# A change to a kernel

A Trainium2 kernel in raw Bass. Each change is traced through the code before it is run; then its result is given, and at the end why.

## The kernel

This version passes the check below.

~~~python
from contextlib import ExitStack
import concourse.bass as bass
from concourse import mybir
P = 128
F32 = mybir.dt.float32
F32R = mybir.dt.float32r
BF16 = mybir.dt.bfloat16
I32 = mybir.dt.int32
U32 = mybir.dt.uint32
ALU = mybir.AluOpType
ACT = mybir.ActivationFunctionType
LANG_BIAS = 5.0
SCALING0 = 32.0 / 16.0
WARM = 6
def two_block_kernel(nc, x, adapter_id, adapter_list, language_id, w, aw, b0, a1, b1, out, *, tokens_per_batch,
                     experts, rank, adapters):
    _, NB, K, TB = x.shape
    D = K * P
    AWN = aw.shape[2]
    H = experts * rank
    TILES = TB // P
    BPG = P // rank
    GT = BPG * tokens_per_batch
    GPB = TB // GT
    NG = NB * GPB
    CW = 32
    CT = P // CW
    BPT = CW // rank
    NT = BPT * tokens_per_batch
    assert H == P and GPB == 2 and K == 4 and TILES == 4 and TILES // 2 * AWN <= 512
    SLOTS = 2 * GPB
    with ExitStack() as ctx:
        def sb(name, shape, dt=F32):
            return ctx.enter_context(nc.sbuf_tensor(name, shape, dt))
        def psum(name):
            return ctx.enter_context(nc.psum_tensor(name, [P, 512], F32))
        def sem(name):
            return ctx.enter_context(nc.semaphore(name))
        xs = sb("xs", [P, NB, K, TB])
        x_hi, x_lo = sb("x_hi", [P, 2, K, TB], F32R), sb("x_lo", [P, 2, K, TB], F32R)
        ws = sb("ws", [P, K, K, P])
        w_hi, w_lo = sb("w_hi", [P, K, K, P], F32R), sb("w_lo", [P, K, K, P], F32R)
        aws = sb("aws", [P, K, AWN])
        b0s = sb("b0s", [P, D])
        b0_hi, b0_lo = sb("b0_hi", [P, D], F32R), sb("b0_lo", [P, D], F32R)
        rows = sb("rows", [P, SLOTS, D])
        b1s = sb("b1s", [P, NG, BPG * rank, K])
        a1_hi, a1_lo = sb("a1_hi", [P, SLOTS, D], F32R), sb("a1_lo", [P, SLOTS, D], F32R)
        logits = sb("logits", [P, TILES, experts])
        top = sb("top", [P, TILES, 8])
        top_at = sb("top_at", [P, TILES, 8], U32)
        gap = sb("gap", [P, TILES])
        gap_exp = sb("gap_exp", [P, TILES])
        denom = sb("denom", [P, TILES])
        inv = sb("inv", [P, TILES])
        weight = sb("weight", [P, TILES, 2])
        picked = sb("picked", [P, TILES, 2, experts])
        picked_w = sb("picked_w", [P, TILES, 2, experts])
        gate = sb("gate", [P, TILES, experts])
        gated = sb("gated", [P, TILES, H])
        gt_hi, gt_lo = sb("gt_hi", [P, TB], F32R), sb("gt_lo", [P, TB], F32R)
        down = sb("down", [P, GPB, GT])
        down_hi, down_lo = sb("down_hi", [P, SLOTS, GT], F32R), sb("down_lo", [P, SLOTS, GT], F32R)
        zeros = sb("zeros", [P, 512], BF16)
        table_warm = sb("table_warm", [P, 1])
        ident = sb("ident", [P, P])
        own_batch = sb("own_batch", [P, BPG])
        expert_no = sb("expert_no", [P, experts])
        part_no = sb("part_no", [P, 1], I32)
        rank_no = sb("rank_no", [P, 1], I32)
        adapter_ids = sb("adapter_ids", [P, NG], I32)
        adapter_row = sb("adapter_row", [1, NG * BPG], I32)
        row_wrap = sb("row_wrap", [1, NG * BPG], I32)
        row_wrapped = sb("row_wrapped", [1, NG * BPG], I32)
        row_clamped = sb("row_clamped", [1, NG * BPG], I32)
        wrap = sb("wrap", [P, NG], I32)
        wrapped = sb("wrapped", [P, NG], I32)
        clamped = sb("clamped", [P, NG], I32)
        row_at = sb("row_at", [P, NG], I32)
        language_ids = sb("language_ids", [P, NB, TILES], I32)
        is_language = sb("is_language", [P, NB, TILES, experts])
        bias = sb("bias", [P, NB, TILES, experts])
        main = [psum(f"main{i}") for i in range(4)]
        aw_ps = [psum(f"aw_ps{i}") for i in range(2)]
        side = [psum(f"side{i}") for i in range(2)]
        adapter_loaded, language_loaded = sem("adapter_loaded"), sem("language_loaded")
        x0_loaded = [sem(f"x0_loaded{c}") for c in range(K)]
        x_loaded = [None] + [sem(f"x_loaded{t}") for t in range(1, NB)]
        w_loaded = [sem(f"w_loaded{c}") for c in range(K)]
        aw_loaded = [sem("aw_loaded0"), sem("aw_loaded_rest")]
        b0_loaded = sem("b0_loaded")
        rows_loaded = [sem(f"rows_loaded{g}") for g in range(NG)]
        b1_loaded = [sem(f"b1_loaded{g}") for g in range(NG)]
        stored = sem("stored")
        const_step, const_ready = sem("const_step"), sem("const_ready")
        x_lo_ready, a1_lo_ready, w_lo_ready = sem("x_lo_ready"), sem("a1_lo_ready"), sem("w_lo_ready")
        w_hi_ready, b0_hi_ready = sem("w_hi_ready"), sem("b0_hi_ready")
        x_hi_ready, a1_hi_ready = sem("x_hi_ready"), sem("a1_hi_ready")
        gt_hi_ready, down_hi_ready = sem("gt_hi_ready"), sem("down_hi_ready")
        exp_ready = sem("exp_ready")
        zeros_ready, w0_hi_ready, w0_lo_ready = sem("zeros_ready"), sem("w0_hi_ready"), sem("w0_lo_ready")
        b0_lo_ready = sem("b0_lo_ready")
        x0_lo_ready, x1_ready = sem("x0_lo_ready"), sem("x1_ready")
        gt_lo_ready = sem("gt_lo_ready")
        down_ready, down_lo_ready = sem("down_ready"), sem("down_lo_ready")
        gap_ready, gated_ready = sem("gap_ready"), sem("gated_ready")
        x2_ready, row_at_ready, row_clamped_ready = sem("x2_ready"), sem("row_at_ready"), sem("row_clamped_ready")
        vector_step = sem("vector_step")
        aw_done, base_done, lora_done = sem("aw_done"), sem("base_done"), sem("lora_done")
        gt_done, down_done, up_done = sem("gt_done"), sem("down_done"), sem("up_done")
        up_banks = [main[1:] + side[:1]] * (NB - 2) + [main[1:] + aw_ps[:1]]
        last_banks = main + side + aw_ps
        def h_parts(u):
            if u == 0:
                banks, n = [side[1], side[0]] + aw_ps, 1
            else:
                banks, n = aw_ps, TILES // 2
            return [(slice(i * n, (i + 1) * n), bank[:, 0:n * AWN].rearrange("p (j n) -> p j n", j=n))
                    for i, bank in enumerate(banks)]
        block = ctx.enter_context(nc.Block())
        @block.sync
        def _(sp):
            for c in range(K):
                sp.dma_start(xs[:, 0, c, :], x[:, 0, c, :]).then_inc(x0_loaded[c], 16)
            sp.dma_start(ws[:, 0], w[:, 0]).then_inc(w_loaded[0], 16)
            sp.dma_start(ws[:, 1], w[:, 1]).then_inc(w_loaded[1], 16)
            sp.dma_start(adapter_ids[:], adapter_id).then_inc(adapter_loaded, 16)
            sp.dma_start(adapter_row[:], adapter_list).then_inc(adapter_loaded, 16)
            sp.dma_start(language_ids[:], language_id.rearrange("p (t j) -> p t j", t=NB)).then_inc(language_loaded, 16)
            sp.dma_start(ws[:, 2], w[:, 2]).then_inc(w_loaded[2], 16)
            sp.dma_start(b0s[:], b0).then_inc(b0_loaded, 16)
            sp.dma_start(ws[:, 3], w[:, 3]).then_inc(w_loaded[3], 16)
            sp.dma_start(xs[:, 1], x[:, 1]).then_inc(x_loaded[1], 16)
            def load_b1(g):
                _, ids = nc.values_load_multi_w_load_instructions(
                    row_clamped[0:1, g * BPG:(g + 1) * BPG], engines=[mybir.EngineType.SP], min_val=0,
                    max_val=adapters - 1, skip_runtime_bounds_check_because="VectorE clamped them")
                for b, adapter in enumerate(ids):
                    sp.dma_start(b1s[:, g, b * rank:(b + 1) * rank],
                                 b1[bass.ds(adapter, 1)].rearrange("a p (r k) -> p (a r) k", k=K))\
                      .then_inc(b1_loaded[g], 16)
            sp.wait_ge(row_clamped_ready, 1)
            for t in range(NB):
                for g in range(t * GPB, (t + 1) * GPB):
                    load_b1(g)
                if t + 2 < NB:
                    sp.dma_start(xs[:, t + 2], x[:, t + 2]).then_inc(x_loaded[t + 2], 16)
            for t in range(NB - 1):
                for c in range(K):
                    sp.wait_ge(x2_ready, t * K + c + 1)
                    sp.dma_start(out[:, t, c, :], xs[:, t, c, :]).then_inc(stored, 16)
            for s in range(GPB):
                n = slice(s * GT, (s + 1) * GT)
                for c in range(2, K + 1, 2):
                    sp.wait_ge(x2_ready, (NB - 1) * K + s * K + c)
                    sp.dma_start(out[:, NB - 1, c - 2:c, n], xs[:, NB - 1, c - 2:c, n]).then_inc(stored, 16)
            sp.wait_ge(stored, 16 * (K * (NB - 1) + GPB * K // 2))
        @block.gpsimd
        def _(pool):
            nc.gpsimd.iota(part_no[:], [[0, 1]], base=0, channel_multiplier=1).then_inc(const_ready, 1)
            nc.gpsimd.iota(expert_no[:], [[1, experts]], base=0, channel_multiplier=0,
                           allow_small_or_imprecise_dtypes=True).then_inc(const_ready, 1)
            nc.gpsimd.memset(ident[:], 0.0).then_inc(const_step, 1)
            nc.gpsimd.memset(own_batch[:], 1.0).then_inc(const_step, 1)
            pool.wait_ge(const_step, 2)
            nc.gpsimd.affine_select(out=ident[:], in_=ident[:], compare_op=ALU.not_equal, fill=1.0, base=0,
                                    pattern=[[-1, P]], channel_multiplier=1).then_inc(const_ready, 1)
            nc.gpsimd.affine_select(out=own_batch[:], in_=own_batch[:], compare_op=ALU.is_ge, fill=0.0, base=0,
                                    pattern=[[-rank, BPG]], channel_multiplier=1).then_inc(const_step, 1)
            pool.wait_ge(const_step, 3)
            nc.gpsimd.affine_select(out=own_batch[:], in_=own_batch[:], compare_op=ALU.is_ge, fill=0.0,
                                    base=rank - 1, pattern=[[rank, BPG]],
                                    channel_multiplier=-1).then_inc(const_ready, 1)
            def gather(g):
                if g >= SLOTS:
                    pool.wait_ge(a1_hi_ready, g - SLOTS + 1)
                    pool.wait_ge(a1_lo_ready, g - SLOTS + 1)
                nc.gpsimd.indirect_dma_start(
                    rows[:, g % SLOTS], None, a1,
                    bass.IndirectOffsetOnAxis(ap=row_at[:, g:g + 1], axis=0)).then_inc(rows_loaded[g], 16)
            def split_a1(g):
                pool.wait_ge(a1_hi_ready, g + 1)
                if g >= SLOTS:
                    pool.wait_ge(up_done, K * (g // GPB - 1))
                s = g % SLOTS
                nc.gpsimd.tensor_tensor(a1_lo[:, s], rows[:, s], a1_hi[:, s].bitcast(F32),
                                        ALU.subtract).then_inc(a1_lo_ready, 1)
            for c in range(1, K):
                pool.wait_ge(w_hi_ready, c)
                nc.gpsimd.tensor_tensor(w_lo[:, c], ws[:, c], w_hi[:, c].bitcast(F32),
                                        ALU.subtract).then_inc(w_lo_ready, 1)
            pool.wait_ge(row_at_ready, 1)
            for g in range(GPB):
                gather(g)
            for t in range(1, NB + 1):
                if t < NB:
                    for c in range(K):
                        pool.wait_ge(x_hi_ready, t * K + c + 1)
                        if t >= 2 and c == 0:
                            pool.wait_ge(base_done, (t - 1) * K)
                        nc.gpsimd.tensor_tensor(x_lo[:, t % 2, c], xs[:, t, c], x_hi[:, t % 2, c].bitcast(F32),
                                                ALU.subtract).then_inc(x_lo_ready, 1)
                if t == 1:
                    for g in range(GPB, SLOTS):
                        gather(g)
                for g in range((t - 1) * GPB, t * GPB):
                    split_a1(g)
                    if g >= 1 and g - 1 + SLOTS < NG:
                        gather(g - 1 + SLOTS)
        @block.scalar
        def _(act):
            act.dma_start(aws[:, 0], aw[:, 0]).then_inc(aw_loaded[0], 16)
            act.dma_start(aws[:, 1:], aw[:, 1:]).then_inc(aw_loaded[1], 16)
            act.wait_ge(zeros_ready, 1)
            nc.scalar.activation(table_warm[:], zeros[:, 0:1], ACT.Exp)
            def round_hi(dst, src, ready):
                nc.scalar.activation(dst, src, ACT.Copy).then_inc(ready, 1)
            def w_half(c):
                act.wait_ge(w_loaded[c], 16)
                round_hi(w_hi[:, c], ws[:, c], w_hi_ready)
            def x_half(t, c):
                if t == 0:
                    act.wait_ge(x0_loaded[c], 16)
                elif c == 0:
                    act.wait_ge(x_loaded[t], 16)
                    if t >= 2:
                        act.wait_ge(base_done, (t - 1) * K)
                round_hi(x_hi[:, t % 2, c], xs[:, t, c], x_hi_ready)
            def a1_half(g):
                act.wait_ge(rows_loaded[g], 16)
                if g >= SLOTS:
                    act.wait_ge(up_done, K * (g // GPB - 1))
                round_hi(a1_hi[:, g % SLOTS], rows[:, g % SLOTS], a1_hi_ready)
            def exp_gap(u):
                act.wait_ge(gap_ready, u + 1)
                nc.scalar.activation(gap_exp[:], gap[:], ACT.Exp).then_inc(exp_ready, 1)
            def gt_half(u):
                act.wait_ge(gt_done, u + 1)
                if u >= 1:
                    act.wait_ge(lora_done, u * K)
                round_hi(gt_hi[:], side[1][:], gt_hi_ready)
            def down_half(g):
                act.wait_ge(down_ready, g + 1)
                if g >= SLOTS:
                    act.wait_ge(up_done, K * (g // GPB - 1))
                round_hi(down_hi[:, g % SLOTS], down[:, g % GPB], down_hi_ready)
            for c in range(K):
                x_half(0, c)
            for c in range(1, K):
                w_half(c)
            act.wait_ge(b0_loaded, 16)
            round_hi(b0_hi[:], b0s[:], b0_hi_ready)
            exp_gap(0)
            for c in range(K):
                x_half(1, c)
            gt_half(0)
            for t in range(NB - 1):
                if t == 0:
                    for g in range(GPB):
                        a1_half(g)
                exp_gap(t + 1)
                for g in range(t * GPB, (t + 1) * GPB):
                    down_half(g)
                gt_half(t + 1)
                for g in range((t + 1) * GPB, (t + 2) * GPB):
                    a1_half(g)
                if t + 2 < NB:
                    for c in range(K):
                        x_half(t + 2, c)
            for g in range((NB - 1) * GPB, NG):
                down_half(g)
        @block.vector
        def _(dve):
            steps = [0]
            def then_wait(instruction):
                steps[0] += 1
                instruction.then_inc(vector_step, 1)
                dve.wait_ge(vector_step, steps[0])
            def split_lo(dst, src, hi, ready):
                nc.vector.tensor_tensor(dst, src, hi.bitcast(F32), ALU.subtract).then_inc(ready, 1)
            def top_two(u):
                dve.wait_ge(aw_done, u + 1)
                for j, h in h_parts(u):
                    last = nc.vector.tensor_tensor(logits[:, j], h[:, :, H:AWN], bias[:, u, j], ALU.add)
                then_wait(last)
                for j in range(TILES):
                    last = nc.vector.max(top[:, j], logits[:, j])
                then_wait(last)
                nc.vector.tensor_tensor(gap[:], top[:, :, 1], top[:, :, 0], ALU.subtract).then_inc(gap_ready, 1)
            def pick():
                for j in range(TILES):
                    last = nc.vector.max_index(top_at[:, j], top[:, j], logits[:, j])
                then_wait(last)
                then_wait(nc.vector.tensor_tensor(
                    picked[:], top_at[:, :, 0:2].unsqueeze(3).broadcast_to([P, TILES, 2, experts]),
                    expert_no[:].unsqueeze(1).unsqueeze(1).broadcast_to([P, TILES, 2, experts]), ALU.is_equal))
            def gate_h(u):
                dve.wait_ge(exp_ready, u + 1)
                then_wait(nc.vector.tensor_scalar(denom[:], gap_exp[:], 1.0, None, ALU.add))
                then_wait(nc.vector.reciprocal(inv[:], denom[:]))
                nc.vector.tensor_scalar(weight[:, :, 0], inv[:], SCALING0, None, ALU.mult)
                then_wait(nc.vector.scalar_tensor_tensor(weight[:, :, 1], gap_exp[:], SCALING0, inv[:],
                                                         ALU.mult, ALU.mult))
                then_wait(nc.vector.tensor_tensor(
                    picked_w[:], picked[:], weight[:].unsqueeze(3).broadcast_to([P, TILES, 2, experts]), ALU.mult))
                then_wait(nc.vector.tensor_tensor(gate[:], picked_w[:, :, 0], picked_w[:, :, 1], ALU.add))
                if u >= 1:
                    dve.wait_ge(gt_done, u)
                for j, h in h_parts(u):
                    last = nc.vector.tensor_tensor(
                        gated[:, j].rearrange("p j (e r) -> p j e r", e=experts),
                        h[:, :, 0:H].rearrange("p j (e r) -> p j e r", e=experts),
                        gate[:, j].unsqueeze(3).broadcast_to([P, j.stop - j.start, experts, rank]), ALU.mult)
                    if j.stop in (TILES // 2, TILES):
                        last.then_inc(gated_ready, 1)
            def add_x1(t, c):
                dve.wait_ge(lora_done, t * K + c + 1)
                nc.vector.tensor_tensor(xs[:, t, c], main[c][:], xs[:, t, c], ALU.add).then_inc(x1_ready, 1)
            def add_x1_last(s):
                n = slice(s * GT, (s + 1) * GT)
                dve.wait_ge(lora_done, NB * K)
                nc.vector.tensor_tensor(xs[:, NB - 1, K - 1, n], main[K - 1][:, n], xs[:, NB - 1, K - 1, n],
                                        ALU.add).then_inc(x1_ready, 1)
            def mask_down(g):
                dve.wait_ge(down_done, g + 1)
                spread = [P, CT, BPT, tokens_per_batch]
                nc.vector.tensor_tensor(
                    down[:, g % GPB].rearrange("p (j b n) -> p j b n", j=CT, b=BPT),
                    side[g % 2][:, 0:NT].rearrange("p (b n) -> p b n", b=BPT).unsqueeze(1).broadcast_to(spread),
                    own_batch[:].rearrange("p (j b) -> p j b", j=CT).unsqueeze(3).broadcast_to(spread),
                    ALU.mult).then_inc(down_ready, 1)
            def down_rest(g):
                dve.wait_ge(down_hi_ready, g + 1)
                split_lo(down_lo[:, g % SLOTS], down[:, g % GPB], down_hi[:, g % SLOTS], down_lo_ready)
            def gt_rest(u):
                dve.wait_ge(gt_hi_ready, u + 1)
                split_lo(gt_lo[:], side[1][:], gt_hi[:], gt_lo_ready)
            def add_x2_last(s, c):
                n = slice(s * GT, (s + 1) * GT)
                dve.wait_ge(up_done, (NB - 1) * K + s * K + c + 1)
                nc.vector.tensor_tensor(xs[:, NB - 1, c, n], last_banks[s * K + c][:, 0:GT], xs[:, NB - 1, c, n],
                                        ALU.add).then_inc(x2_ready, 1)
            def add_x2(t, c):
                dve.wait_ge(up_done, t * K + c + 1)
                nc.vector.tensor_tensor(xs[:, t, c], up_banks[t][c][:], xs[:, t, c],
                                        ALU.add).then_inc(x2_ready, 1)
            nc.vector.memset(zeros[:], 0.0).then_inc(zeros_ready, 1)
            for c in range(K):
                dve.wait_ge(x_hi_ready, c + 1)
                split_lo(x_lo[:, 0, c], xs[:, 0, c], x_hi[:, 0, c], x0_lo_ready)
            dve.wait_ge(w_loaded[0], 16)
            nc.vector.tensor_copy(w_hi[:, 0], ws[:, 0]).then_inc(w0_hi_ready, 1)
            dve.wait_ge(w0_hi_ready, 1)
            split_lo(w_lo[:, 0], ws[:, 0], w_hi[:, 0], w0_lo_ready)
            dve.wait_ge(const_ready, 2)
            dve.wait_ge(adapter_loaded, 32)
            then_wait(nc.vector.tensor_scalar(rank_no[:], part_no[:], rank - 1, None, ALU.bitwise_and))
            then_wait(nc.vector.tensor_scalar(wrap[:], adapter_ids[:], 0.0, float(adapters), ALU.is_lt, ALU.mult))
            then_wait(nc.vector.tensor_tensor(wrapped[:], wrap[:], adapter_ids[:], ALU.add))
            then_wait(nc.vector.tensor_scalar(clamped[:], wrapped[:], 0.0, float(adapters - 1), ALU.max, ALU.min))
            nc.vector.scalar_tensor_tensor(row_at[:], clamped[:], float(rank), rank_no[:].broadcast_to([P, NG]),
                                           ALU.mult, ALU.add).then_inc(row_at_ready, 1)
            then_wait(nc.vector.tensor_scalar(row_wrap[:], adapter_row[:], 0.0, float(adapters), ALU.is_lt, ALU.mult))
            then_wait(nc.vector.tensor_tensor(row_wrapped[:], row_wrap[:], adapter_row[:], ALU.add))
            nc.vector.tensor_scalar(row_clamped[:], row_wrapped[:], 0.0, float(adapters - 1), ALU.max,
                                    ALU.min).then_inc(row_clamped_ready, 1)
            dve.wait_ge(language_loaded, 16)
            then_wait(nc.vector.tensor_tensor(
                is_language[:].rearrange("p t j e -> p (t j) e"),
                language_ids[:].rearrange("p t j -> p (t j)").unsqueeze(2).broadcast_to([P, NB * TILES, experts]),
                expert_no[:].unsqueeze(1).broadcast_to([P, NB * TILES, experts]), ALU.is_equal))
            then_wait(nc.vector.tensor_scalar(bias[:], is_language[:], LANG_BIAS, None, ALU.mult))
            dve.wait_ge(b0_hi_ready, 1)
            split_lo(b0_lo[:], b0s[:], b0_hi[:], b0_lo_ready)
            top_two(0)
            pick()
            gate_h(0)
            gt_rest(0)
            dve.wait_ge(const_ready, 4)
            for t in range(NB):
                more = t + 1 < NB
                for c in range(K):
                    if c == (K - 1 if t else 1) and more:
                        top_two(t + 1)
                    if more or c < K - 1:
                        add_x1(t, c)
                if more:
                    pick()
                    gate_h(t + 1)
                    for g in range(t * GPB, (t + 1) * GPB):
                        mask_down(g)
                    for g in range(t * GPB, (t + 1) * GPB):
                        down_rest(g)
                    gt_rest(t + 1)
                    for c in range(K if t < NB - 2 else K - 1):
                        add_x2(t, c)
            for s in range(GPB):
                add_x1_last(s)
            mask_down(NG - 2)
            add_x2(NB - 2, K - 1)
            down_rest(NG - 2)
            mask_down(NG - 1)
            for i in range(GPB * K):
                if i == 2:
                    down_rest(NG - 1)
                add_x2_last(*divmod(i, K))
        @block.tensor
        def _(pe):
            def base(t, c):
                s = t % 2
                if c == 0:
                    pe.wait_ge(w0_hi_ready, 1)
                else:
                    pe.wait_ge(w_hi_ready, c)
                if t >= 1:
                    if c == 0:
                        pe.wait_ge(x1_ready, (t - 1) * K + 1)
                    else:
                        pe.wait_ge(x2_ready, (t - 1) * K + c)
                for k in range(K):
                    if c == 0:
                        pe.wait_ge(x_hi_ready, t * K + k + 1)
                    nc.tensor.matmul(main[c][:], w_hi[:, c, k], x_hi[:, s, k], start=(k == 0), stop=False)
                if c == 0:
                    pe.wait_ge(w0_lo_ready, 1)
                else:
                    pe.wait_ge(w_lo_ready, c)
                for k in range(K):
                    nc.tensor.matmul(main[c][:], w_lo[:, c, k], x_hi[:, s, k], start=False, stop=False)
                for k in range(K):
                    if t == 0 and c == 0:
                        pe.wait_ge(x0_lo_ready, k + 1)
                    elif c == 0:
                        pe.wait_ge(x_lo_ready, (t - 1) * K + k + 1)
                    last = nc.tensor.matmul(main[c][:], w_hi[:, c, k], x_lo[:, s, k], start=False, stop=False)
                last.then_inc(base_done, 1)
            def lora(t, c):
                if c == 0:
                    pe.wait_ge(gt_hi_ready, t + 1)
                    pe.wait_ge(b0_hi_ready, 1)
                    pe.wait_ge(b0_lo_ready, 1)
                m = slice(c * P, (c + 1) * P)
                nc.tensor.matmul(main[c][:], b0_hi[:, m], gt_hi[:], start=False, stop=False)
                nc.tensor.matmul(main[c][:], b0_lo[:, m], gt_hi[:], start=False, stop=False)
                if c == 0:
                    pe.wait_ge(gt_lo_ready, t + 1)
                nc.tensor.matmul(main[c][:], b0_hi[:, m], gt_lo[:], start=False, stop=True).then_inc(lora_done, 1)
            def aw_product(u, j, k):
                h = [h[:, j - js.start] for js, h in h_parts(u) if js.start <= j < js.stop][0]
                return nc.tensor.matmul(h, xs[:, u, k, j * P:(j + 1) * P], aws[:, k], start=(k == 0), stop=(k == K - 1))
            def aw_first():
                for k in range(K):
                    if k <= 1:
                        pe.wait_ge(aw_loaded[k], 16)
                    pe.wait_ge(x0_loaded[k], 16)
                    for j in range(TILES):
                        last = aw_product(0, j, k)
                last.then_inc(aw_done, 1)
            def aw_tiles(u):
                pe.wait_ge(x_loaded[u], 16)
                pe.wait_ge(gated_ready, u * 2)
                for j in range(TILES):
                    for k in range(K):
                        last = aw_product(u, j, k)
                last.then_inc(aw_done, 1)
            def gt_transposes(u):
                pe.wait_ge(gated_ready, u * 2 + 1)
                if u == 0:
                    pe.wait_ge(const_ready, 3)
                else:
                    pe.wait_ge(down_ready, u * GPB)
                for j in range(TILES):
                    if j == TILES // 2:
                        pe.wait_ge(gated_ready, u * 2 + 2)
                    last = nc.tensor.transpose(side[1][:, j * P:(j + 1) * P], gated[:, j], ident[:])
                last.then_inc(gt_done, 1)
            def down_part(g, k):
                t, s = g // GPB, g % GPB
                if t == NB - 1 and k == K - 1:
                    pe.wait_ge(x1_ready, NB * K + s)
                else:
                    pe.wait_ge(x1_ready, t * K + k + 1)
                if k == 0:
                    pe.wait_ge(b1_loaded[g], 16 * BPG)
                    if s == 1:
                        pe.wait_ge(gt_lo_ready, t + 1)
                    elif 1 <= t < NB - 1:
                        pe.wait_ge(x2_ready, t * K)
                for j in range(CT):
                    n = s * GT + j * NT
                    last = nc.tensor.matmul(side[s][j * CW:(j + 1) * CW, 0:NT], b1s[:, g, j * CW:(j + 1) * CW, k],
                                            xs[:, t, k, n:n + NT], start=(k == 0), stop=(k == K - 1),
                                            tile_position=(0, j * CW))
                if k == K - 1:
                    last.then_inc(down_done, 1)
            def up_group(g, c, out_ap, done):
                a, m = g % SLOTS, slice(c * P, (c + 1) * P)
                if c == 0:
                    pe.wait_ge(a1_lo_ready, g + 1)
                    pe.wait_ge(down_hi_ready, g + 1)
                nc.tensor.matmul(out_ap, a1_hi[:, a, m], down_hi[:, a], start=True, stop=False)
                nc.tensor.matmul(out_ap, a1_lo[:, a, m], down_hi[:, a], start=False, stop=False)
                if c == 0:
                    pe.wait_ge(down_lo_ready, g + 1)
                last = nc.tensor.matmul(out_ap, a1_hi[:, a, m], down_lo[:, a], start=False, stop=True)
                if done:
                    last.then_inc(up_done, 1)
            def up(t, c):
                bank = up_banks[t][c]
                if bank in main:
                    pe.wait_ge(x1_ready, t * K + main.index(bank) + 1)
                for s in range(GPB):
                    up_group(t * GPB + s, c, bank[:, s * GT:(s + 1) * GT], s == GPB - 1)
            def up_last(s, c):
                if last_banks[s * K + c] in aw_ps[:1]:
                    pe.wait_ge(x2_ready, (NB - 1) * K)
                up_group((NB - 1) * GPB + s, c, last_banks[s * K + c][:, 0:GT], True)
            pe.wait_ge(zeros_ready, 1)
            for _ in range(WARM):
                nc.tensor.matmul(main[0][:], zeros[:, 0:P], zeros[:], start=True, stop=True)
            aw_first()
            base(0, 0)
            base(0, 1)
            base(0, 2)
            gt_transposes(0)
            base(0, 3)
            for c in range(K):
                if c == 1:
                    aw_tiles(1)
                lora(0, c)
            for t in range(NB - 1):
                for k in range(K - 1):
                    down_part(t * GPB, k)
                    down_part(t * GPB + 1, k)
                down_part(t * GPB, K - 1)
                down_part(t * GPB + 1, K - 1)
                base(t + 1, 0)
                gt_transposes(t + 1)
                for c in range(K if t < NB - 2 else K - 1):
                    up(t, c)
                lora(t + 1, 0)
                for c in range(1, K):
                    if c == K - 1 and t + 2 < NB:
                        aw_tiles(t + 2)
                    base(t + 1, c)
                    lora(t + 1, c)
            for k in range(K):
                down_part(NG - 2, k)
            up(NB - 2, K - 1)
            for k in range(K):
                down_part(NG - 1, k)
            for i in range(GPB * K):
                up_last(*divmod(i, K))
def kernel(x, itok_B_0_7, itok_B_4_50, L0_cond_W, L0_cond_Wr, L0_cond_A, L0_cond_B, L1_cond_A, L1_cond_B):
    import numpy as np
    import concourse.bacc as bacc
    from concourse.bass_utils import run_bass_kernel_spmd
    x, w, wr, a0, b0, a1, b1 = (np.asarray(v) for v in (
        x, L0_cond_W, L0_cond_Wr, L0_cond_A, L0_cond_B, L1_cond_A, L1_cond_B))
    adapter, language = np.asarray(itok_B_4_50), np.asarray(itok_B_0_7)
    B, T, D = x.shape
    E, R, _ = a0.shape
    NA = a1.shape[0]
    K, TB = D // P, 512
    NB = B * T // TB
    arrays = {
        "x_t": x.reshape(NB, TB, K, P).transpose(3, 0, 2, 1),
        "adapter_id": np.repeat(adapter.reshape(-1, P // R).T, R, axis=0),
        "adapter_list": adapter.reshape(1, B),
        "language_id": np.repeat(language.reshape(-1, P // T).T, T, axis=0),
        "w_t": w.reshape(K, P, K, P).transpose(3, 0, 2, 1),
        "aw_t": np.concatenate([a0.reshape(E * R, D), wr]).T.reshape(K, P, -1).transpose(1, 0, 2),
        "b0_t": b0.transpose(0, 2, 1).reshape(E * R, D),
        "a1_t": a1.transpose(0, 2, 1).reshape(NA * R, D),
        "b1_t": b1.reshape(NA, R, K, P).transpose(0, 3, 1, 2).reshape(NA, P, R * K),
    }
    arrays = {k: np.ascontiguousarray(v) for k, v in arrays.items()}
    nc = bacc.Bacc("TRN2", target_bir_lowering=False, num_devices=1)
    aps = [nc.dram_tensor(k, v.shape, mybir.dt.from_np(v.dtype), kind="ExternalInput").ap() for k, v in arrays.items()]
    out = nc.dram_tensor("out_t", arrays["x_t"].shape, F32, kind="ExternalOutput").ap()
    two_block_kernel(nc, *aps, out, tokens_per_batch=T, experts=E, rank=R, adapters=NA)
    r = run_bass_kernel_spmd(nc, [arrays], core_ids=[0])
    return r.results[0]["out_t"].transpose(1, 3, 2, 0).reshape(B, T, D)
~~~

## The check

Each version is built for the chip and then run in the instruction-level simulator with its race detector on. The run must end, and the outputs must be finite and agree with the reference within bounds. A version can fail by a data race, a semaphore race, a deadlock, NaN or inf, wrong values, a read of memory that it has not written, or a refusal by the build. The simulator fills memory that was never written with NaN and refuses most reads of bytes that still belong to an earlier tile. The race detector takes semaphore waits and drains, with what follows from them, as order. Queue order serves between TensorE's matmuls and transposes, except in the row-tile case below; on another engine it does not order a compute instruction's write after an earlier compute instruction's read, whatever the distance. It also counts as data races, when nothing orders them, two engines on one PSUM bank and 32-partition quadrant, reads included; two matmuls from different row tiles of one tiling mode into one bank and quadrant; and two Pool instructions in which different Q7 cores both read or both write the same 16 partitions, the cores being counted from each operand's start partition. A wait on an engine's compute instruction covers its earlier compute instructions. Most reads of SBUF or PSUM bytes last written under another tensor's name are refused, padding included.

## Change 1, to the kernel above

~~~diff
--- before.py
+++ after.py
@@ -45,7 +45,8 @@
         b0_hi, b0_lo = sb("b0_hi", [P, D], F32R), sb("b0_lo", [P, D], F32R)
         rows = sb("rows", [P, SLOTS, D])
         b1s = sb("b1s", [P, NG, BPG * rank, K])
-        a1_hi, a1_lo = sb("a1_hi", [P, SLOTS, D], F32R), sb("a1_lo", [P, SLOTS, D], F32R)
+        a1_ops = sb("a1_ops", [P, SLOTS, 2, D], F32R)
+        a1_hi, a1_rest = sb("a1_hi", [P, GPB, D], F32R), sb("a1_rest", [P, GPB, D])
         logits = sb("logits", [P, TILES, experts])
         top = sb("top", [P, TILES, 8])
         top_at = sb("top_at", [P, TILES, 8], U32)
@@ -60,11 +61,12 @@
         gated = sb("gated", [P, TILES, H])
         gt_hi, gt_lo = sb("gt_hi", [P, TB], F32R), sb("gt_lo", [P, TB], F32R)
         down = sb("down", [P, GPB, GT])
-        down_hi, down_lo = sb("down_hi", [P, SLOTS, GT], F32R), sb("down_lo", [P, SLOTS, GT], F32R)
+        down_ops = sb("down_ops", [P, SLOTS, 2, GT], F32R)
         zeros = sb("zeros", [P, 512], BF16)
         table_warm = sb("table_warm", [P, 1])
         ident = sb("ident", [P, P])
         own_batch = sb("own_batch", [P, BPG])
+        own_in_half = sb("own_in_half", [P, BPG // 2])
         expert_no = sb("expert_no", [P, experts])
         part_no = sb("part_no", [P, 1], I32)
         rank_no = sb("rank_no", [P, 1], I32)
@@ -95,7 +97,7 @@
         const_step, const_ready = sem("const_step"), sem("const_ready")
         x_lo_ready, a1_lo_ready, w_lo_ready = sem("x_lo_ready"), sem("a1_lo_ready"), sem("w_lo_ready")
         w_hi_ready, b0_hi_ready = sem("w_hi_ready"), sem("b0_hi_ready")
-        x_hi_ready, a1_hi_ready = sem("x_hi_ready"), sem("a1_hi_ready")
+        x_hi_ready, a1_hi_ready, a1_packed = sem("x_hi_ready"), sem("a1_hi_ready"), sem("a1_packed")
         gt_hi_ready, down_hi_ready = sem("gt_hi_ready"), sem("down_hi_ready")
         exp_ready = sem("exp_ready")
         zeros_ready, w0_hi_ready, w0_lo_ready = sem("zeros_ready"), sem("w0_hi_ready"), sem("w0_lo_ready")
@@ -103,13 +105,20 @@
         x0_lo_ready, x1_ready = sem("x0_lo_ready"), sem("x1_ready")
         gt_lo_ready = sem("gt_lo_ready")
         down_ready, down_lo_ready = sem("down_ready"), sem("down_lo_ready")
+        pads_ready = sem("pads_ready")
         gap_ready, gated_ready = sem("gap_ready"), sem("gated_ready")
         x2_ready, row_at_ready, row_clamped_ready = sem("x2_ready"), sem("row_at_ready"), sem("row_clamped_ready")
         vector_step = sem("vector_step")
         aw_done, base_done, lora_done = sem("aw_done"), sem("base_done"), sem("lora_done")
         gt_done, down_done, up_done = sem("gt_done"), sem("down_done"), sem("up_done")
-        up_banks = [main[1:] + side[:1]] * (NB - 2) + [main[1:] + aw_ps[:1]]
+        PARTS = K * GPB
+        EARLY = PARTS - 2
+        up_banks = [main[1:] + side[:1] + aw_ps + (side[:1] + aw_ps[:1] if t < NB - 2 else aw_ps)
+                    for t in range(NB - 1)]
         last_banks = main + side + aw_ps
+        halves = [slice(0, P // 2), slice(P // 2, P)]
+        def packed(g):
+            return g // GPB < NB - 1
         def h_parts(u):
             if u == 0:
                 banks, n = [side[1], side[0]] + aw_ps, 1
@@ -147,12 +156,12 @@
                     sp.dma_start(xs[:, t + 2], x[:, t + 2]).then_inc(x_loaded[t + 2], 16)
             for t in range(NB - 1):
                 for c in range(K):
-                    sp.wait_ge(x2_ready, t * K + c + 1)
+                    sp.wait_ge(x2_ready, t * PARTS + (c + 1) * GPB)
                     sp.dma_start(out[:, t, c, :], xs[:, t, c, :]).then_inc(stored, 16)
             for s in range(GPB):
                 n = slice(s * GT, (s + 1) * GT)
                 for c in range(2, K + 1, 2):
-                    sp.wait_ge(x2_ready, (NB - 1) * K + s * K + c)
+                    sp.wait_ge(x2_ready, (NB - 1) * PARTS + s * K + c)
                     sp.dma_start(out[:, NB - 1, c - 2:c, n], xs[:, NB - 1, c - 2:c, n]).then_inc(stored, 16)
             sp.wait_ge(stored, 16 * (K * (NB - 1) + GPB * K // 2))
         @block.gpsimd
@@ -181,10 +190,15 @@
             def split_a1(g):
                 pool.wait_ge(a1_hi_ready, g + 1)
                 if g >= SLOTS:
-                    pool.wait_ge(up_done, K * (g // GPB - 1))
+                    pool.wait_ge(up_done, PARTS * (g // GPB - 1))
                 s = g % SLOTS
-                nc.gpsimd.tensor_tensor(a1_lo[:, s], rows[:, s], a1_hi[:, s].bitcast(F32),
-                                        ALU.subtract).then_inc(a1_lo_ready, 1)
+                if packed(g):
+                    if g >= GPB:
+                        pool.wait_ge(a1_packed, g - GPB + 1)
+                    hi, lo = a1_hi[:, g % GPB], a1_rest[:, g % GPB]
+                else:
+                    hi, lo = a1_ops[:, s, 0], a1_ops[:, s, 1]
+                nc.gpsimd.tensor_tensor(lo, rows[:, s], hi.bitcast(F32), ALU.subtract).then_inc(a1_lo_ready, 1)
             for c in range(1, K):
                 pool.wait_ge(w_hi_ready, c)
                 nc.gpsimd.tensor_tensor(w_lo[:, c], ws[:, c], w_hi[:, c].bitcast(F32),
@@ -229,8 +243,21 @@
             def a1_half(g):
                 act.wait_ge(rows_loaded[g], 16)
                 if g >= SLOTS:
-                    act.wait_ge(up_done, K * (g // GPB - 1))
-                round_hi(a1_hi[:, g % SLOTS], rows[:, g % SLOTS], a1_hi_ready)
+                    act.wait_ge(up_done, PARTS * (g // GPB - 1))
+                s = g % SLOTS
+                if packed(g):
+                    if g >= GPB:
+                        act.wait_ge(a1_lo_ready, g - GPB + 1)
+                    round_hi(a1_hi[:, g % GPB], rows[:, s], a1_hi_ready)
+                else:
+                    round_hi(a1_ops[:, s, 0], rows[:, s], a1_hi_ready)
+            def pack_a1(g):
+                act.wait_ge(a1_lo_ready, g + 1)
+                s = g % SLOTS
+                for h, own in enumerate(halves):
+                    nc.scalar.activation(a1_ops[own, s, h], a1_hi[own, g % GPB], ACT.Copy)
+                    last = nc.scalar.activation(a1_ops[halves[1 - h], s, h], a1_rest[own, g % GPB], ACT.Copy)
+                last.then_inc(a1_packed, 1)
             def exp_gap(u):
                 act.wait_ge(gap_ready, u + 1)
                 nc.scalar.activation(gap_exp[:], gap[:], ACT.Exp).then_inc(exp_ready, 1)
@@ -242,8 +269,16 @@
             def down_half(g):
                 act.wait_ge(down_ready, g + 1)
                 if g >= SLOTS:
-                    act.wait_ge(up_done, K * (g // GPB - 1))
-                round_hi(down_hi[:, g % SLOTS], down[:, g % GPB], down_hi_ready)
+                    act.wait_ge(up_done, PARTS * (g // GPB - 1))
+                s = g % SLOTS
+                if packed(g):
+                    for to in (0, 1):
+                        for h, own in enumerate(halves):
+                            last = nc.scalar.activation(down_ops[halves[h ^ to], s, h, 0:GT // 2],
+                                                        down[own, g % GPB, 0:GT // 2], ACT.Copy)
+                        last.then_inc(down_hi_ready, 1)
+                else:
+                    round_hi(down_ops[:, s, 0], down[:, g % GPB], down_hi_ready)
             for c in range(K):
                 x_half(0, c)
             for c in range(1, K):
@@ -258,6 +293,8 @@
                 if t == 0:
                     for g in range(GPB):
                         a1_half(g)
+                    for g in range(GPB):
+                        pack_a1(g)
                 exp_gap(t + 1)
                 for g in range(t * GPB, (t + 1) * GPB):
                     down_half(g)
@@ -267,6 +304,8 @@
                 if t + 2 < NB:
                     for c in range(K):
                         x_half(t + 2, c)
+                    for g in range((t + 1) * GPB, (t + 2) * GPB):
+                        pack_a1(g)
             for g in range((NB - 1) * GPB, NG):
                 down_half(g)
         @block.vector
@@ -323,27 +362,45 @@
                                         ALU.add).then_inc(x1_ready, 1)
             def mask_down(g):
                 dve.wait_ge(down_done, g + 1)
-                spread = [P, CT, BPT, tokens_per_batch]
+                tiles, own = (CT // 2, own_in_half) if packed(g) else (CT, own_batch)
+                spread = [P, tiles, BPT, tokens_per_batch]
                 nc.vector.tensor_tensor(
-                    down[:, g % GPB].rearrange("p (j b n) -> p j b n", j=CT, b=BPT),
+                    down[:, g % GPB, 0:tiles * NT].rearrange("p (j b n) -> p j b n", j=tiles, b=BPT),
                     side[g % 2][:, 0:NT].rearrange("p (b n) -> p b n", b=BPT).unsqueeze(1).broadcast_to(spread),
-                    own_batch[:].rearrange("p (j b) -> p j b", j=CT).unsqueeze(3).broadcast_to(spread),
+                    own[:].rearrange("p (j b) -> p j b", j=tiles).unsqueeze(3).broadcast_to(spread),
                     ALU.mult).then_inc(down_ready, 1)
             def down_rest(g):
-                dve.wait_ge(down_hi_ready, g + 1)
-                split_lo(down_lo[:, g % SLOTS], down[:, g % GPB], down_hi[:, g % SLOTS], down_lo_ready)
+                s = g % SLOTS
+                if packed(g):
+                    dve.wait_ge(down_hi_ready, 2 * g + 1)
+                    for h, own in enumerate(halves):
+                        last = nc.vector.tensor_tensor(
+                            down_ops[own, s, h, GT // 2:], down[own, g % GPB, 0:GT // 2],
+                            down_ops[own, s, h, 0:GT // 2].bitcast(F32), ALU.subtract)
+                    last.then_inc(down_lo_ready, 1)
+                else:
+                    dve.wait_ge(down_hi_ready, NG - GPB + g + 1)
+                    split_lo(down_ops[:, s, 1], down[:, g % GPB], down_ops[:, s, 0], down_lo_ready)
             def gt_rest(u):
                 dve.wait_ge(gt_hi_ready, u + 1)
                 split_lo(gt_lo[:], side[1][:], gt_hi[:], gt_lo_ready)
             def add_x2_last(s, c):
                 n = slice(s * GT, (s + 1) * GT)
-                dve.wait_ge(up_done, (NB - 1) * K + s * K + c + 1)
+                dve.wait_ge(up_done, (NB - 1) * PARTS + s * K + c + 1)
                 nc.vector.tensor_tensor(xs[:, NB - 1, c, n], last_banks[s * K + c][:, 0:GT], xs[:, NB - 1, c, n],
                                         ALU.add).then_inc(x2_ready, 1)
-            def add_x2(t, c):
-                dve.wait_ge(up_done, t * K + c + 1)
-                nc.vector.tensor_tensor(xs[:, t, c], up_banks[t][c][:], xs[:, t, c],
-                                        ALU.add).then_inc(x2_ready, 1)
+            def add_x2(t, i):
+                def one(i, part):
+                    c, s = divmod(i, GPB)
+                    to = xs[:, t, c, s * GT:(s + 1) * GT].rearrange("p (h n) -> p h n", h=2)
+                    return nc.vector.tensor_tensor(
+                        to, up_banks[t][i][:].rearrange("p (h q n) -> p h q n", h=2, q=2)[:, :, part], to, ALU.add)
+                for i2 in (i, i + 1):
+                    dve.wait_ge(up_done, t * PARTS + i2 + 1)
+                    last = one(i2, 0)
+                then_wait(last)
+                for i2 in (i, i + 1):
+                    one(i2, 1).then_inc(x2_ready, 1)
             nc.vector.memset(zeros[:], 0.0).then_inc(zeros_ready, 1)
             for c in range(K):
                 dve.wait_ge(x_hi_ready, c + 1)
@@ -370,6 +427,8 @@
                 language_ids[:].rearrange("p t j -> p (t j)").unsqueeze(2).broadcast_to([P, NB * TILES, experts]),
                 expert_no[:].unsqueeze(1).broadcast_to([P, NB * TILES, experts]), ALU.is_equal))
             then_wait(nc.vector.tensor_scalar(bias[:], is_language[:], LANG_BIAS, None, ALU.mult))
+            for h in range(2):
+                nc.vector.memset(down_ops[halves[1 - h], :, h, GT // 2:].bitcast(F32), 0.0).then_inc(pads_ready, 1)
             dve.wait_ge(b0_hi_ready, 1)
             split_lo(b0_lo[:], b0s[:], b0_hi[:], b0_lo_ready)
             top_two(0)
@@ -377,9 +436,14 @@
             gate_h(0)
             gt_rest(0)
             dve.wait_ge(const_ready, 4)
+            then_wait(nc.vector.tensor_tensor(own_in_half[:], own_batch[:, 0:BPG // 2], own_batch[:, BPG // 2:],
+                                              ALU.add))
             for t in range(NB):
                 more = t + 1 < NB
                 for c in range(K):
+                    if c == 1 and 1 <= t:
+                        if t < NB - 1:
+                            add_x2(t - 1, EARLY)
                     if c == (K - 1 if t else 1) and more:
                         top_two(t + 1)
                     if more or c < K - 1:
@@ -392,12 +456,12 @@
                     for g in range(t * GPB, (t + 1) * GPB):
                         down_rest(g)
                     gt_rest(t + 1)
-                    for c in range(K if t < NB - 2 else K - 1):
-                        add_x2(t, c)
+                    for i in range(0, EARLY, 2):
+                        add_x2(t, i)
             for s in range(GPB):
                 add_x1_last(s)
             mask_down(NG - 2)
-            add_x2(NB - 2, K - 1)
+            add_x2(NB - 2, EARLY)
             down_rest(NG - 2)
             mask_down(NG - 1)
             for i in range(GPB * K):
@@ -416,7 +480,7 @@
                     if c == 0:
                         pe.wait_ge(x1_ready, (t - 1) * K + 1)
                     else:
-                        pe.wait_ge(x2_ready, (t - 1) * K + c)
+                        pe.wait_ge(x2_ready, (t - 1) * PARTS + c)
                 for k in range(K):
                     if c == 0:
                         pe.wait_ge(x_hi_ready, t * K + k + 1)
@@ -459,6 +523,8 @@
             def aw_tiles(u):
                 pe.wait_ge(x_loaded[u], 16)
                 pe.wait_ge(gated_ready, u * 2)
+                if u >= 2:
+                    pe.wait_ge(x2_ready, (u - 1) * PARTS)
                 for j in range(TILES):
                     for k in range(K):
                         last = aw_product(u, j, k)
@@ -484,8 +550,8 @@
                     pe.wait_ge(b1_loaded[g], 16 * BPG)
                     if s == 1:
                         pe.wait_ge(gt_lo_ready, t + 1)
-                    elif 1 <= t < NB - 1:
-                        pe.wait_ge(x2_ready, t * K)
+                    elif t >= 1:
+                        pe.wait_ge(x2_ready, t * PARTS if t < NB - 1 else (t - 1) * PARTS + EARLY)
                 for j in range(CT):
                     n = s * GT + j * NT
                     last = nc.tensor.matmul(side[s][j * CW:(j + 1) * CW, 0:NT], b1s[:, g, j * CW:(j + 1) * CW, k],
@@ -493,28 +559,37 @@
                                             tile_position=(0, j * CW))
                 if k == K - 1:
                     last.then_inc(down_done, 1)
-            def up_group(g, c, out_ap, done):
-                a, m = g % SLOTS, slice(c * P, (c + 1) * P)
+            def up(t, i):
+                bank = up_banks[t][i]
+                c, s = divmod(i, GPB)
+                g, a = t * GPB + s, (t * GPB + s) % SLOTS
+                if i < GPB:
+                    pe.wait_ge(a1_packed, g + 1)
+                    pe.wait_ge(down_hi_ready, 2 * g + 2)
+                    pe.wait_ge(down_lo_ready, g + 1)
+                    pe.wait_ge(pads_ready, 2)
+                if bank in main:
+                    pe.wait_ge(x1_ready, t * K + main.index(bank) + 1)
+                if i >= EARLY:
+                    pe.wait_ge(x2_ready, t * PARTS + up_banks[t].index(bank) + 1)
+                for h in range(2):
+                    last = nc.tensor.matmul(bank[:, h * GT:(h + 1) * GT], a1_ops[:, a, h, c * P:(c + 1) * P],
+                                            down_ops[:, a, h], start=True, stop=True)
+                last.then_inc(up_done, 1)
+            def up_last(s, c):
+                g, a, m = NG - GPB + s, (NG - GPB + s) % SLOTS, slice(c * P, (c + 1) * P)
+                bank = last_banks[s * K + c]
+                if bank in aw_ps:
+                    pe.wait_ge(x2_ready, (NB - 1) * PARTS)
                 if c == 0:
                     pe.wait_ge(a1_lo_ready, g + 1)
-                    pe.wait_ge(down_hi_ready, g + 1)
-                nc.tensor.matmul(out_ap, a1_hi[:, a, m], down_hi[:, a], start=True, stop=False)
-                nc.tensor.matmul(out_ap, a1_lo[:, a, m], down_hi[:, a], start=False, stop=False)
+                    pe.wait_ge(down_hi_ready, NG - GPB + g + 1)
+                nc.tensor.matmul(bank[:, 0:GT], a1_ops[:, a, 0, m], down_ops[:, a, 0], start=True, stop=False)
+                nc.tensor.matmul(bank[:, 0:GT], a1_ops[:, a, 1, m], down_ops[:, a, 0], start=False, stop=False)
                 if c == 0:
                     pe.wait_ge(down_lo_ready, g + 1)
-                last = nc.tensor.matmul(out_ap, a1_hi[:, a, m], down_lo[:, a], start=False, stop=True)
-                if done:
-                    last.then_inc(up_done, 1)
-            def up(t, c):
-                bank = up_banks[t][c]
-                if bank in main:
-                    pe.wait_ge(x1_ready, t * K + main.index(bank) + 1)
-                for s in range(GPB):
-                    up_group(t * GPB + s, c, bank[:, s * GT:(s + 1) * GT], s == GPB - 1)
-            def up_last(s, c):
-                if last_banks[s * K + c] in aw_ps[:1]:
-                    pe.wait_ge(x2_ready, (NB - 1) * K)
-                up_group((NB - 1) * GPB + s, c, last_banks[s * K + c][:, 0:GT], True)
+                nc.tensor.matmul(bank[:, 0:GT], a1_ops[:, a, 0, m], down_ops[:, a, 1], start=False, stop=True)\
+                  .then_inc(up_done, 1)
             pe.wait_ge(zeros_ready, 1)
             for _ in range(WARM):
                 nc.tensor.matmul(main[0][:], zeros[:, 0:P], zeros[:], start=True, stop=True)
@@ -536,17 +611,21 @@
                 down_part(t * GPB + 1, K - 1)
                 base(t + 1, 0)
                 gt_transposes(t + 1)
-                for c in range(K if t < NB - 2 else K - 1):
-                    up(t, c)
+                for i in range(EARLY):
+                    up(t, i)
                 lora(t + 1, 0)
                 for c in range(1, K):
                     if c == K - 1 and t + 2 < NB:
                         aw_tiles(t + 2)
                     base(t + 1, c)
+                    if c == 1 and t < NB - 2:
+                        for i in range(EARLY, PARTS):
+                            up(t, i)
                     lora(t + 1, c)
             for k in range(K):
                 down_part(NG - 2, k)
-            up(NB - 2, K - 1)
+            for i in range(EARLY, PARTS):
+                up(NB - 2, i)
             for k in range(K):
                 down_part(NG - 1, k)
             for i in range(GPB * K):
~~~

### Trace

1. The diff in order.
   - Buffers: `a1_ops` [P,4,2,D] and `down_ops` [P,4,2,GT] replace the hi/lo pairs. `a1_hi` shrinks to GPB entries. `a1_rest` and `own_in_half` are new.
   - Semaphores: `a1_packed` and `pads_ready` are new.
   - Banks: `up_banks` now has PARTS=8 entries per block, with EARLY=6.
   - SP: the `x2_ready` counts are rescaled.
   - Pool: `split_a1` branches on `packed(g)`.
   - ACT: `a1_half` and `down_half` branch, and `pack_a1` is added.
   - DVE: `mask_down`, `down_rest` and `add_x2` change. Pad memsets, the `own_in_half` add and a late `add_x2` are added.
   - PE: `base`, `aw_tiles`, `down_part`, `up`, `up_last` and the loop order change.

2. Arithmetic. GPB=2 and TB=512 give GT=256, and CW=32 gives NT=64 and CT=4. Partitions 0-63 serve tokens 0-127 of a group, and partitions 64-127 serve tokens 128-255. `mask_down` packed writes `down[:, g, 0:128]` with `own_in_half`, the sum of the two halves of `own_batch`, so each partition keeps its own batch. For half h, `a1_ops` holds hi on its own partitions and rest on the others. `down_ops` holds [hi | lo] on its own partitions and [hi | 0] on the others. Columns 0-127 therefore give a_hi·d_hi + a_rest·d_hi, and columns 128-255 give a_hi·d_lo. `add_x2` views the bank as (h, q, n) and adds q=0 and q=1 into `xs` at s*256+h*128+n. These are the three products that the old form summed.

3. Does the second `start=True` in one bank spoil the first half? The Trainium skill's PSUM page states that `first_mm` clears bits, not data. Each half is a single matmul, so nothing further accumulates on the cleared bits.

4. Who writes every byte of `down_ops`? For a packed slot, ACT writes columns 0:128 on both halves. DVE writes 128: on the own half, and the memsets write 128: on the other half. PE waits `down_hi_ready` 2g+2, `down_lo_ready` g+1 and `pads_ready` 2 at i=0 and i=1, once for each s. All bytes are covered. The last block rewrites both planes in full. The memset takes a `bitcast(F32)` view of F32R storage; zero is the same in either format.

5. Count of `down_hi_ready`. Packed groups give 2 each, 2(NG-2) in all. Unpacked group g then reaches 2(NG-2)+g-(NG-2)+1 = NG-2+g+1, which is `NG - GPB + g + 1`. It matches.

6. `down_rest` waits only 2g+1, so can `mask_down(g+2)` overwrite `down` while ACT still reads it for `to=1`? `mask_down(g+2)` waits `down_done`. PE issues that `down_part` after `up(t,0)` and `up(t,1)`, which waited 2g+2 and `down_lo_ready`. Both the ACT and DVE reads are ordered before it.

7. The `a1_hi` ring of two. `a1_half(2)` writes slot 0, which `pack_a1(0)` read on the same engine, and its direct waits are `rows_loaded[2]` and `a1_lo_ready` 1. Queue order does not cover a write after a read on ACT. Is there a path through another engine? After `pack_a1(0)` and `pack_a1(1)`, ACT issues `exp_gap(1)`, which increments `exp_ready` to 2. DVE waits on that in `gate_h(1)`, then issues `mask_down(0)`, which increments `down_ready`. ACT waits `down_ready` 1 in `down_half(0)`, before `a1_half(2)`. A wait on an engine's compute instruction covers its earlier compute instructions, so the reads are done. At t=1 the same chain orders `pack_a1(2)` before `a1_half(4)`. The path is indirect but complete.

8. `a1_rest`: Pool rewrites it for g>=2 after `a1_packed` g-1, which follows the pack of g-2. Pool reads `a1_hi` under `a1_hi_ready`, and ACT reads `a1_rest` under `a1_lo_ready`. `a1_packed` rides on the last of four activations on one queue.

9. Slots of `a1_ops` and `down_ops`. Group 4 reuses slot 0 after `up_done` 8·(2-1)=8, all eight parts of block 0. For the last block, (NB-2)·8 covers every earlier user of its slots. PE increments once per part, so 8 per block.

10. Banks. `up(t,0..2)` uses main[1..3], each behind `x1_ready`. Part 3 uses side[0], whose reader `mask_down(2t)` precedes `down_hi_ready`. Parts 4 and 5 use `aw_ps`, whose reader `gate_h(t+1)` precedes the `gated_ready` waits in `gt_transposes(t+1)`. Late parts for t<NB-2 use side[0] after 8t+4 and `aw_ps[0]` after 8t+5. For NB-2 they use `aw_ps[0]` after +5 and `aw_ps[1]` after +6. Each threshold is that bank's earlier part plus one.

11. Reuse afterwards. `base(t+1,c)` waits 8t+c, the add of part c-1, which holds main[c]. `down_part` with s=0 waits 8t for a middle block, and for the last block (NB-2)·8+6, which covers side[0] at part 3. `aw_tiles(u>=2)` waits (u-1)·8, all parts of u-2. `up_last` reaches main[0] and main[3] after `x1_ready` NB·K+1, and waits 8(NB-1) for both `aw_ps` banks.

12. Deadlock at a middle trip. PE: `base(t+1,1)`, `up(t,6)`, `up(t,7)`, `lora(t+1,1)`. DVE: six early adds at the end of trip t, then `add_x1(t+1,0)` on `lora(t+1,0)`, then `add_x2(t,6)`, then `add_x1(t+1,1)`. PE reaches `aw_tiles(t+2)` with 8(t+1) already attainable, before DVE's `top_two`. Each pair in `add_x2` needs two `up_done` counts that PE gives without the pair's own adds. ACT's `pack_a1(2t+2)` follows `x_half(t+2)`, and Pool does `x_lo(t+2)` before `split_a1(2t+2)`: the same order. On the first trip, `pack_a1(0)` needs only rows and x_half(1) through Pool. At the tail, `add_x2(NB-2, 6)` precedes `down_rest(NG-2)`, and PE issues both late parts before `down_part(NG-1)`. No cycle appears.

13. DVE hazards. In `add_x2`, part 1 rewrites the `xs` slice that part 0 wrote; `then_wait(last)` on the second part-0 add covers both. `own_in_half` is followed by `then_wait`, after `const_ready` 4. The pad memsets come before any user through `pads_ready` on PE. The last `down_rest` rewrites pad bytes after `down_hi_ready`, which follows `up_done` where slots recur.

14. Legality. Shifted activations start at 0 or 64 with 64 partitions. The inputs of `down_rest` share a start quadrant. Each `add_x2` has one PSUM input, and Pool touches only SBUF. SBUF grows by 8 KiB for `a1_hi` and `a1_rest` plus a few bytes; NB is not printed, so the total cannot be formed.

15. Forecast. No fault was found. The riskiest access is `a1_half(g)` rewriting `a1_hi` after ACT's own pack; `act.wait_ge(down_ready, g + 1)` in `down_half`, reached through `exp_ready`, closes it. The remaining doubt is the build's view of an F32 memset into F32R storage, and space. A pass is the likelier result.

Verdict before the run: it passes the check (chance of passing: 77 in 100).

### Result

The version passed the check.

## Why change 1 passed

A near version failed with a data race:

~~~text
RaceCondition: Serialization hazard (Pool instruction with Q7 core 4 writing SBUF partitions 64-79 then Pool instruction with Q7 core 0 writing SBUF partitions 64-79): the earlier instruction is Pool instruction #15 and engine Pool is only synchronized with Pool instructions through #11 when the current instruction issues; two Q7 cores both reading, or both writing, the same 16 SBUF partitions at the same time can corrupt data and hang the Pool engine (seen on trn2 hardware). Make the Pool engine wait for the earlier instruction's completion before it issues the current one.
Earlier instruction:
[cut]
~~~

From that version to this one (the hunks that bear on the fault; 6 others are left out):

~~~diff
--- before.py
+++ after.py
@@ -192,17 +194,14 @@
                 s = g % SLOTS
                 if packed(g):
-                    for h, own in enumerate(halves):
-                        last = nc.gpsimd.tensor_tensor(a1_ops[halves[1 - h], s, h], rows[own, s],
-                                                       a1_ops[own, s, h].bitcast(F32), ALU.subtract)
-                else:
-                    last = nc.gpsimd.tensor_tensor(a1_ops[:, s, 1], rows[:, s], a1_ops[:, s, 0].bitcast(F32),
-                                                   ALU.subtract)
-                last.then_inc(a1_lo_ready, 1)
+                    if g >= GPB:
+                        pool.wait_ge(a1_packed, g - GPB + 1)
+                    hi, lo = a1_hi[:, g % GPB], a1_rest[:, g % GPB]
+                else:
+                    hi, lo = a1_ops[:, s, 0], a1_ops[:, s, 1]
+                nc.gpsimd.tensor_tensor(lo, rows[:, s], hi.bitcast(F32), ALU.subtract).then_inc(a1_lo_ready, 1)
             for c in range(1, K):
                 pool.wait_ge(w_hi_ready, c)
                 nc.gpsimd.tensor_tensor(w_lo[:, c], ws[:, c], w_hi[:, c].bitcast(F32),
                                         ALU.subtract).then_inc(w_lo_ready, 1)
-            for h in range(2):
-                nc.gpsimd.memset(down_ops[halves[1 - h], :, h, GT // 2:].bitcast(F32), 0.0).then_inc(const_ready, 1)
             pool.wait_ge(row_at_ready, 1)
             for g in range(GPB):
@@ -248,8 +247,16 @@
                 s = g % SLOTS
                 if packed(g):
-                    nc.scalar.activation(a1_ops[halves[0], s, 0], rows[halves[0], s], ACT.Copy)
-                    round_hi(a1_ops[halves[1], s, 1], rows[halves[1], s], a1_hi_ready)
+                    if g >= GPB:
+                        act.wait_ge(a1_lo_ready, g - GPB + 1)
+                    round_hi(a1_hi[:, g % GPB], rows[:, s], a1_hi_ready)
                 else:
                     round_hi(a1_ops[:, s, 0], rows[:, s], a1_hi_ready)
+            def pack_a1(g):
+                act.wait_ge(a1_lo_ready, g + 1)
+                s = g % SLOTS
+                for h, own in enumerate(halves):
+                    nc.scalar.activation(a1_ops[own, s, h], a1_hi[own, g % GPB], ACT.Copy)
+                    last = nc.scalar.activation(a1_ops[halves[1 - h], s, h], a1_rest[own, g % GPB], ACT.Copy)
+                last.then_inc(a1_packed, 1)
             def exp_gap(u):
                 act.wait_ge(gap_ready, u + 1)
@@ -417,4 +428,6 @@
                 expert_no[:].unsqueeze(1).broadcast_to([P, NB * TILES, experts]), ALU.is_equal))
             then_wait(nc.vector.tensor_scalar(bias[:], is_language[:], LANG_BIAS, None, ALU.mult))
+            for h in range(2):
+                nc.vector.memset(down_ops[halves[1 - h], :, h, GT // 2:].bitcast(F32), 0.0).then_inc(pads_ready, 1)
             dve.wait_ge(b0_hi_ready, 1)
             split_lo(b0_lo[:], b0s[:], b0_hi[:], b0_lo_ready)
~~~

The place most open to breakage is Pool work next to Pool work. The rule, stated by the check and the message: two different Q7 cores must not both read or both write the same 16 partitions in Pool instructions that nothing orders, and cores count from each operand's start partition. The Trainium skill's GPSIMD page adds that consecutive Pool instructions are no barrier between cores.

The near version had Pool operands starting at partition 64: the pad memset on `down_ops[halves[1 - h], ...]` and the subtract into `a1_ops[halves[1 - h], s, h]`. There core 0 writes 64-79, while in a full-height write core 4 does. The message reports exactly this but does not name the pair. Likely it is `w_lo[:, c]` followed at once by the memset for h=0, with no wait on Pool between them.

Here `nc.gpsimd.tensor_tensor(lo, rows[:, s], hi.bitcast(F32), ALU.subtract)` spans all 128 partitions from 0. The half-height moves went to `pack_a1` on ACT and the memsets to DVE. Every Pool compute operand now starts at 0, so core 4 always serves 64-79. In the earlier passing kernel the same `w_lo` lines were safe for that reason.

The new ACT work adds a ring of two in `a1_hi`; its reuse is ordered through `exp_ready`, `gate_h` and `down_ready`.

On a chip. No chip run of this version is shown, and a pass in the simulator leaves that open.

The trace in hindsight. The forecast was right. Steps 7 to 11 carried it: the `a1_hi` ring, the slot reuse after `up_done` 8 and the bank thresholds all hold on recount. The gap is an omission: step 14 tests Pool only with "Pool touches only SBUF" and never maps Q7 cores to start partitions, the rule the near version broke. Step 15 therefore names the `a1_hi` rewrite as riskiest without that check. Its open doubts, space and the F32 memset into F32R storage, are settled for the build by the pass.

To carry over. When a change moves half-height work between partition halves, check each Pool operand's start partition against neighbouring Pool instructions, because a start at 64 hands partitions 64-79 to core 0 instead of core 4.
